# A change to a kernel

A Trainium2 kernel in Tile. Each change is traced through the code before it is run; then its result is given, and at the end why.

## The inputs

The reference program's inputs, by name, type and shape:

~~~text
x: float32 [8, 256, 128]
ctx_512: float32 [8, 1601, 64]
L0_xattn_Wq: float32 [128, 128]
L0_xattn_bq: float32 [128]
L0_xattn_Wk: float32 [64, 128]
L0_xattn_bk: float32 [128]
L0_xattn_Wv: float32 [64, 128]
L0_xattn_bv: float32 [128]
L0_xattn_Wo: float32 [128, 128]
L0_xattn_bo: float32 [128]
L0_ffn_gamma1: float32 [128]
L0_ffn_Wq: float32 [128, 128]
L0_ffn_bq: float32 [128]
L0_ffn_Wdown: float32 [128, 64]
L0_ffn_bdown: float32 [64]
L0_ffn_Wup: float32 [64, 256]
L0_ffn_bup: float32 [256]
L0_ffn_Wo: float32 [128, 128]
L0_ffn_bo: float32 [128]
L0_ffn_gamma2: float32 [128]
L0_ffn_Wg: float32 [128, 8]
L0_ffn_bg: float32 [8]
L0_ffn_We: float32 [8, 128, 128]
L1_xattn_Wq: float32 [128, 1024]
L1_xattn_Wk: float32 [64, 1024]
L1_xattn_Wv: float32 [64, 1024]
L1_xattn_Wo: float32 [1024, 128]
L1_xattn_bo: float32 [128]
L1_ffn_w1: float32 [512, 128]
L1_ffn_conv_w: float32 [512, 1, 3]
L1_ffn_conv_b: float32 [512]
L1_ffn_w2: float32 [128, 512]
L2_xattn_Wq: float32 [128, 128]
L2_xattn_bq: float32 [128]
L2_xattn_Wk: float32 [64, 128]
L2_xattn_bk: float32 [128]
L2_xattn_Wv: float32 [64, 128]
L2_xattn_bv: float32 [128]
L2_ffn_macro_w: float32 [128, 4]
L2_ffn_micro_w: float32 [4, 128, 2]
L2_ffn_gate_w: float32 [8, 128, 256]
L2_ffn_up_w: float32 [8, 128, 256]
L2_ffn_down_w: float32 [8, 256, 128]
L3_xattn_Wq: float32 [128, 128]
L3_xattn_Wkv: float32 [256, 64]
L3_xattn_Wo: float32 [128, 128]
L3_ffn_gate_w: float32 [32, 128]
L3_ffn_gate_bias: float32 [32]
L3_ffn_w_gate: float32 [32, 64, 128]
L3_ffn_w_up: float32 [32, 64, 128]
L3_ffn_w_down: float32 [32, 128, 64]
L3_ffn_sh_gate: float32 [128, 128]
L3_ffn_sh_up: float32 [128, 128]
L3_ffn_sh_down: float32 [128, 128]
~~~

## The kernel

This version passes the check below. Parts that the changes do not touch are left out, as marked.

~~~python
from contextlib import ExitStack, contextmanager
import concourse.bass as bass
import concourse.tile as tile
from concourse import mybir
from concourse.masks import make_identity
from concourse._compat import with_exitstack
F32 = mybir.dt.float32
F32R = mybir.dt.float32r
AF = mybir.ActivationFunctionType
ALU = mybir.AluOpType
AX = mybir.AxisListType
P = 128
# ... lines 13 to 15 left out
LQ = 256
# ... lines 17 to 22 left out
KW = LK + 1
RING = 4
# ... lines 25 to 27 left out
def decoder_kernel(ctx: ExitStack, tc: tile.TileContext, a: dict, out: bass.AP):
    nc = tc.nc
    PS = bass.MemoryType.PSUM
# ... lines 31 to 35 left out
    ps = {}
    big = {}
    @contextmanager
    def psum(**bufs):
        with ExitStack() as es:
            for n, k in bufs.items():
                ps[n] = es.enter_context(tc.tile_pool(name=f"ps_{n}", bufs=k, space=PS))
            yield
            ps.clear()
    def pm():
        return ps["m"].tile([P, 512], F32, tag="m", name="pm")
    def po():
        return ps["o"].tile([P, 512], F32, tag="o", name="o")
    def ps2(name):
        return ps["s"].tile([P, 2, 512], F32, tag="s", name=name)
# ... lines 51 to 175 left out
        pt = pm()
# ... lines 177 to 179 left out
        pt = pm()
# ... lines 181 to 232 left out
    def refine(pool, r, x, name, eng=nc.gpsimd):
        t = pool.tile([P, x.shape[-1]], F32, tag=name, name=name)
        for _ in range(3):
# ... lines 236 to 260 left out
    class Scratch:
        SAME = dict(f0_h2="f0_h", f0_h2T="f0_hT", f0_mixT="f0_q", f0_y2="f0_dT", f0_mixed="f0_yb")
        def __init__(self, tiles):
            self.tiles = tiles
            self.free = [n for _, n in tiles]
            self.at = {}
        def tile(self, shape, dt, tag=None, name=None, bufs=None):
            n = 1
            for x in shape[1:]:
                n *= x
            tag = self.SAME.get(tag or name, tag or name)
            if tag not in self.at:
                i = min((i for i in range(len(self.free)) if self.free[i] >= n), key=lambda i: self.free[i])
                self.at[tag] = i, self.tiles[i][1] - self.free[i], n
                self.free[i] -= n
            i, at, room = self.at[tag]
            assert n <= room
            t = self.tiles[i][0][0:shape[0], at:at + n]
            if len(shape) > 2:
                axes = " ".join(f"a{x}" for x in range(len(shape) - 1))
                t = t.rearrange(f"p ({axes}) -> p {axes}", **{f"a{x}": v for x, v in enumerate(shape[1:])})
            return t
# ... lines 283 to 288 left out
    def wide(layers, before, extra):
        with ExitStack() as es:
            one = es.enter_context(tc.tile_pool(name="wi1", bufs=1))
            two = es.enter_context(tc.tile_pool(name="wi2", bufs=2))
            es.enter_context(psum(s=4, t=2, o=1, m=1))
            es.enter_context(tc.manual_schedule())
            A = [one.tile([P, n, 2, DC], F32, name=f"A{l}") for l, (n, _) in enumerate(layers)]
            B = [one.tile([P, n, D], F32, name=f"B{l}") for l, (n, _) in enumerate(layers)]
            bias = {}
            ct, v, y, yT, q, own = {}, {}, {}, {}, {}, {}
            def load_batch(k):
                ct[k] = two.tile([P, KW], F32R, tag="ct", name="ct")
                nc.sync.dma_start(out=ct[k].bitcast(F32), in_=ctd[k[1]])
# ... lines 302 to 304 left out
            bp = es.enter_context(tc.tile_pool(name="before", bufs=1))
# ... lines 306 to 338 left out
            def scores(n, c):
                k, h, j = jobs[n]
                st[n, c] = ps["s"].tile([P, 512], F32, tag="s", name="st")
                at, w = 512 * c, min(512, KW - 512 * c)
                for i in range(2):
                    nc.tensor.matmul(st[n, c][:, 0:w], lhsT=q[k, h][i][:, j * P:(j + 1) * P],
                                     rhs=ct[k][:, at:at + w], start=(i == 0), stop=(i == 1))
            def maximum(n, c):
# ... lines 347 to 349 left out
                if c == 3:
                    shift = ls[n][:, 4:5]
                    nc.vector.tensor_reduce(shift, ls[n][:, 0:4], AX.X, ALU.max, negate=True)
                    k, _, j = jobs[n]
# ... lines 354 to 363 left out
            def turn(n, i):
                t = ps["t"].tile([P, 512], F32, tag="t", name="t")
                p = turned[n, i] = two.tile([P, 512], F32, tag="pt", name="pt", bufs=5)
# ... lines 367 to 389 left out
            def project(n):
                (l, _), h, j = jobs[n]
                nc.tensor.matmul(o[n][:, P:P + D], lhsT=tail[n], rhs=B[l][:, h, :], start=True, stop=True)
            def add(n):
                (_, b), h, j = jobs[n]
# ... lines 395 to 414 left out
            with tc.tile_pool(name="fold", bufs=2) as fp:
# ... lines 416 to 427 left out
            for n, (_, h, j) in enumerate(jobs):
# ... lines 429 to 461 left out
    def maps1(two, A, B):
# ... lines 463 to 465 left out
        def turn(k):
# ... lines 467 to 469 left out
            pt = ps["t"].tile([P, 512], F32, tag="t", name="t")
# ... lines 471 to 481 left out
            made[k] = wqT, mk, mv
        def products(k):
            wqT, mk, mv = made.pop(k)
            pa, pb = pm(), po()
            nc.tensor.matmul(pa[:, 0:hb * DC], lhsT=wqT, rhs=mk.rearrange("p h c -> p (h c)"), start=True, stop=True)
            for h in range(hb):
                nc.tensor.matmul(pb[:, h * D:(h + 1) * D], lhsT=mv[:, h, :, :].rearrange("p s c -> p (s c)"),
                                 rhs=big["1"][1][:, k, :], start=True, stop=True)
            pv = pa[:, 0:hb * DC].rearrange("p (h c) -> p h c", c=DC)
            for s in range(2):
                nc.vector.tensor_scalar(A[:, hb * k:hb * k + hb, s, :], pv, DC ** -0.5, None, ALU.mult)
            nc.scalar.copy(B[:, hb * k:hb * k + hb, :], pb[:, 0:hb * D].rearrange("p (h f) -> p h f", f=D))
        n = 8
        return [lambda k=k: (k < n and turn(k), k and products(k - 1)) for k in range(n + 1)]
    def maps2(one, two, A, B, bias):
        wqT, wkT = (two.tile([P, P], F32, name=f"m2_{n}") for n in ("wqT", "wkT"))
        def queries():
            flip(wqT, w2q)
        def keys():
            pt = pm()
            for s in range(2):
                nc.tensor.transpose(pt[:, s * DC:(s + 1) * DC], w2k, ident[0:DC, 0:DC])
            nc.scalar.copy(wkT, pt[:, 0:P])
        def fold():
            pt = pm()
            nc.tensor.matmul(pt[:, 0:P], lhsT=wqT, rhs=wkT, start=True, stop=True)
            nc.vector.tensor_copy(A.rearrange("p h s c -> p (h s c)"), pt[:, 0:P])
            nc.vector.tensor_copy(B[:, 0, :], w2v)
        def biases():
            bqs = two.tile([P, P], F32, name="bqs")
            nc.vector.tensor_scalar(bqs, ones, b2q, None, ALU.mult)
            out = one.tile([P, 3], F32, name="biases")
            pt = pm()
            for i, (m, x) in enumerate(((wkT, b2q), (wqT, b2k), (bqs, b2k))):
                nc.tensor.matmul(pt[:, i:i + 1], lhsT=m, rhs=x, start=True, stop=True)
            nc.vector.tensor_copy(out, pt[:, 0:3])
            bias[1] = tuple(out[:, i:i + 1] for i in range(3))
        return [queries, keys, fold, biases]
    def narrow(wq, wkT, wvT, wo, bq, bk, bv, bo, first, after=None, last=None):
        scale = 8 ** -0.5
        with ExitStack() as es:
            one = es.enter_context(tc.tile_pool(name="na1", bufs=1))
            two = es.enter_context(tc.tile_pool(name="na2", bufs=2))
            es.enter_context(psum(m=3, s=4, o=1))
            es.enter_context(tc.manual_schedule())
            def bank():
                return ps["s"].tile([P, 512], F32, tag="s", name="st")
            PIECES = [(at, min(512, LK - at)) for at in range(0, LK, 512)]
            K = [[one.tile([P, KW], F32R, tag=f"K{i}{t}", name=f"K{i}{t}") for t in range(2)] for i in range(RING)]
            Q = [[one.tile([P, LQ], F32R, tag=f"Q{i}{t}", name=f"Q{i}{t}") for t in range(2)] for i in range(RING)]
            V = [one.tile([P, NC * 2 * D + 32], F32, tag=f"V{i}", name=f"V{i}") for i in range(2)]
            M = [one.tile([P, QT, 32], F32R, tag=f"M{i}", name=f"M{i}") for i in range(2)]
            y, yT, ct, raw, khl, qhl, od, sums, rs, ot, stats = ({} for _ in range(11))
            def load_raw(b):
                if first:
                    raw[b] = two.tile([P, NC, DC], F32, tag="raw", name="raw", bufs=1)
                    load_context(raw[b], b)
            def load_ct(b):
                ct[b] = one.tile([P, KW], F32R, name="ct")
                if not first:
                    for at, _ in PIECES if b == 0 else [(0, 0)]:
                        w = min(512, KW - at) if b == 0 else KW
                        nc.sync.dma_start(out=ct[b][:, at:at + w].bitcast(F32), in_=ctd[b][:, at:at + w])
            load_raw(0)
            load_ct(0)
            wk, wv = one.tile([P, P], F32, name="wk2"), one.tile([P, P], F32, name="wv2")
            wkT(bank, wk)
            wvT(bank, wv)
            for t in K[0]:
                nc.gpsimd.memset(t.bitcast(F32), 1.0)
            nc.gpsimd.memset(V[0], 1.0)
            if first:
                load_rest()
                s0 = layernorm_all(one, [0])
            wkh, wkl, wvh, wvl = (one.tile([P, P], F32R, name=n) for n in ("wkh", "wkl", "wvh", "wvl"))
            zero = one.tile([16, LQ], F32R, name="zero")
            nc.vector.memset(zero.bitcast(F32), 0.0)
            for t in Q[0]:
                nc.vector.memset(t.bitcast(F32), 0.0)
            bqs, bout = None, None
# ... lines 562 to 567 stand in the diff
                    c0, c1 = at // P, -(-(at + w) // P)
                    n = nat[at] = two.tile([P, 4, 2, DC], F32R, tag="nat", name="nat")
                    m = P if c1 < NC else LAST
                    dst, src = n[0:m, 0:c1 - c0, :, :], raw[b][0:m, c0:c1, :]
                    if ahead:
                        nc.scalar.copy(dst[:, :, 0, :], src)
                        nc.vector.tensor_tensor(dst[:, :, 1, :], src, dst[:, :, 0, :].bitcast(F32), ALU.subtract)
                    else:
                        nc.gpsimd.tensor_copy(dst[:, :, 0, :], src)
                        nc.gpsimd.tensor_tensor(dst[:, :, 1, :], src, dst[:, :, 0, :].bitcast(F32), ALU.subtract)
                def turn(at, w):
                    pt = bank()
                    c0 = at // P
                    for c in range(c0, -(-(at + w) // P)):
                        m = P if c < NC - 1 else LAST
                        nc.tensor.transpose(pt[:, c * P - at:c * P - at + m],
                                            nat[at][0:m, c - c0, :, :].rearrange("p s d -> p (s d)").bitcast(F32),
                                            ident[0:m, 0:m])
                    nc.scalar.copy(ct[b][:, at:at + w], pt[:, 0:w])
                    if at + w == LK:
                        nc.scalar.copy(ct[b][:, LK:KW], pt[:, w - 1:w])
                        nc.sync.dma_start(out=ctd[b], in_=ct[b].bitcast(F32))
                return ([lambda at=at, w=w: cut(at, w) for at, w in PIECES],
                        [lambda at=at, w=w: turn(at, w) for at, w in PIECES])
            def make_k(b, ahead=False):
                kh, kl = khl[b] = [one.tile([P, KW], F32R, name=n) for n in ("kh", "kl")]
                def part(at, w):
                    pt = bank()
                    for i, u in enumerate((wkh, wkl)):
                        nc.tensor.matmul(pt[:, 0:w], lhsT=u, rhs=ct[b][:, at:at + w], start=(i == 0), stop=(i == 1))
                    hi, lo = kh[:, at:at + w], kl[:, at:at + w]
                    if ahead:
                        if bk is None:
                            split(hi, lo, pt[:, 0:w])
                        else:
                            split_biased(hi, lo, pt[:, 0:w], bk)
                        return
                    k = two.tile([P, 512], F32, tag="k", name="k")
                    if bk is None:
                        nc.scalar.copy(k[:, 0:w], pt[:, 0:w])
                    else:
                        nc.scalar.activation(k[:, 0:w], pt[:, 0:w], AF.Identity, bias=bk, scale=1.0)
                    nc.gpsimd.tensor_copy(hi, k[:, 0:w])
                    nc.gpsimd.tensor_tensor(lo, k[:, 0:w], hi.bitcast(F32), ALU.subtract)
                return [lambda at=at, w=min(512, KW - at): part(at, w) for at, _ in PIECES]
            def make_y(b, ahead=False):
                mean, rstd = stats[b]
                y[b] = two.tile([P, QT, D], F32, tag="ln_y", name="ln_y")
                for j in range(QT):
                    (nc.vector if ahead else nc.gpsimd).tensor_scalar(
                        y[b][:, j, :], X[b][:, j, :], mean[:, j:j + 1], rstd[:, j:j + 1], ALU.subtract, ALU.mult)
            def add_bias(b):
                if bo is not None:
                    nc.gpsimd.tensor_tensor(X[b], X[b], bout[:, None, :].to_broadcast([P, QT, D]), ALU.add)
            def turn_y(b):
                pt = bank()
                for j in range(QT):
                    nc.tensor.transpose(pt[:, j * P:(j + 1) * P], y[b][:, j, :], ident)
                yT[b] = one.tile([P, LQ], F32, name="yT")
                nc.scalar.copy(yT[b], pt[:, 0:LQ])
            def make_q(b, ahead=False):
                pt = bank()
                nc.tensor.matmul(pt[:, 0:LQ], lhsT=wq, rhs=yT[b], start=True, stop=True)
                q = one.tile([P, LQ], F32, name="q")
                if bqs is None:
                    nc.scalar.activation(q, pt[:, 0:LQ], AF.Copy, scale=scale)
                else:
                    nc.scalar.activation(q, pt[:, 0:LQ], AF.Identity, bias=bqs, scale=scale)
                hi, lo = qhl[b] = [two.tile([P, LQ], F32R, tag=n, name=n) for n in ("qh", "ql")]
                if ahead:
                    split(hi, lo, q)
                else:
                    nc.gpsimd.tensor_copy(hi, q)
                    nc.gpsimd.tensor_tensor(lo, q, hi.bitcast(F32), ALU.subtract)
            def make_v(b, ahead=False):
                def part(at, w):
                    pt = bank()
                    c0, c1 = at // P, -(-(at + w) // P)
                    m = P if c1 < NC else LAST
                    for c in range(c0, c1):
                        for i, u in enumerate((wvh, wvl)):
                            nc.tensor.matmul(pt[0:m, (c - c0) * P:(c - c0 + 1) * P],
                                             lhsT=ct[b][:, c * P:c * P + m], rhs=u,
# ... lines 651 to 654 left out
            def place_keys(n, t, at=0, w=KW, engines=(nc.sync,)):
                b, i = divmod(n, 4)
                src = slice(32 * i + 16 * t, 32 * i + 16 * t + 16)
                for r in range(4):
                    engines[r % len(engines)].dma_start(
                        out=K[n % RING][t][r:P:8, at:at + w].bitcast(F32),
# ... lines 661 to 671 left out
            def maxima(n):
                mx = two.tile([P, QT, 4, 4], F32, tag="mx", name="mx", bufs=3)
                last = KW - 1536
                def pair(t, js, at, w):
                    k, q = K[n % RING][t], Q[n % RING][t]
# ... lines 677 to 686 left out
                def shift():
                    m = two.tile([P, QT, 4], F32, tag="mxn", name="mxn")
                    nc.vector.tensor_reduce(m, mx, AX.X, ALU.max, negate=True)
                    mq = M[n % 2].rearrange("p j (h s) -> p j h s", s=8)
                    nc.vector.tensor_copy(mq[:, :, :, 0], m)
                    nc.vector.tensor_tensor(mq[:, :, :, 1], m, mq[:, :, :, 0].bitcast(F32), ALU.subtract)
                order = [(j, at) for at in (0, 512, 1024) for j in range(QT)]
                return [f for t in range(2) for f in
                        (*(lambda j=j, t=t, at=at: pair(t, (j,), at, 512) for j, at in order),
                         lambda t=t: pair(t, range(QT), 1536, last))], shift
            def place_shift(n):
                pt = bank()
                for j in range(QT):
                    nc.tensor.transpose(pt[0:32, j * P:(j + 1) * P], M[n % 2][:, j, :].bitcast(F32), ident)
                st = two.tile([32, LQ], F32, tag="st32", name="st32")
                nc.scalar.copy(st, pt[0:32, 0:LQ])
                for t in range(2):
                    nc.sync.dma_start(out=Q[n % RING][t][4:P:8, :].bitcast(F32), in_=st[16 * t:16 * t + 16, :])
            def finish(b):
                def invert(x):
                    if x == 0:
                        rs[b] = one.tile([P, LQ], F32, name="rs")
                        ot[b] = one.tile([P, LQ], F32, name="ot")
                    at = slice(x * P, (x + 1) * P)
                    nc.vector.reciprocal(rs[b][:, at], sums[b][:, at])
                    nc.gpsimd.tensor_tensor(ot[b][:, at], od[b][:, at], rs[b][:, at], ALU.mult)
                def project():
                    pt = bank()
                    for j in range(QT):
                        nc.tensor.matmul(pt[:, j * D:(j + 1) * D], lhsT=ot[b][:, j * P:(j + 1) * P], rhs=wo,
                                         start=True, stop=True)
                    nc.vector.tensor_tensor(X[b], pt[:, 0:QT * D].rearrange("p (j d) -> p j d", d=D), X[b], ALU.add)
                return [lambda: invert(0), lambda: invert(1), project]
            def left():
                parts = [("ct", one, KW, 1), ("k", two, 512, 2), ("k", two, 512, 2)]
                if first:
                    parts += [("raw", two, NC * DC, 1), ("nat", two, 512, 2), ("nat", two, 512, 2)]
                return Scratch([(pool.tile([P, n], F32, tag=t, name=f"left_{t}", bufs=bufs), n)
                                for t, pool, n, bufs in parts])
            units = NB * 4
            if first:
                stats[0] = tuple(x[:, 0, :] for x in s0)
                make_y(0, True)
                turn_y(0)
            else:
                yT[0] = y0T
            make_q(0, True)
            if first:
                cuts, turns = make_ct(0, True)
                cuts[0]()
                for x in range(len(cuts)):
                    if x + 1 < len(cuts):
                        cuts[x + 1]()
                    turns[x]()
            split(wkh, wkl, wk)
            split(*(t.rearrange("p (a d b) -> p a d b", d=8, b=2) for t in (wvh, wvl)),
                  wv.rearrange("p (a b d) -> p a d b", b=2, d=8))
            k0, *ks = make_k(0, True)
            k0()
            place_keys(0, 0, 0, 512)
            place_queries(0, 0)
            for f in ks:
                f()
            place_keys(0, 0, 512, KW - 512, (nc.sync, nc.scalar))
            place_keys(0, 1, engines=(nc.sync, nc.scalar))
            place_queries(0, 1)
            for f in make_v(0, True):
                f()
            load_raw(1)
            for pair in K[1:]:
                for t in pair:
                    nc.gpsimd.memset(t.bitcast(F32), 1.0)
            for pair in Q[1:]:
                for t in pair:
                    nc.gpsimd.memset(t.bitcast(F32), 0.0)
            for t in M:
                nc.vector.memset(t.bitcast(F32), 0.0)
            for n in (1, 2):
                for t in range(2):
                    place(n, t)
# ... lines 767 to 772 stand in the diff
                if i == 8:
# ... lines 774 to 779 stand in the diff
                nc.vector.tensor_scalar(bvr, ones, bv, None, ALU.mult)
                pt = bank()
                nc.tensor.matmul(pt[:, 0:D], lhsT=bvr, rhs=wo, start=True, stop=True)
                nc.vector.tensor_tensor(bout, pt[:, 0:D], bo, ALU.add)
            for b in range(2):
                add_bias(b)
            rest = layernorm_all(one, range(2, NB))
            for b in range(2, NB):
                stats[b] = tuple(x[:, b - 2, :] for x in rest)
            load_ct(1)
            if first:
# ... lines 791 to 797 stand in the diff
            per = 2 * steps
            tasks = {}
            def plan(m):
                pairs, shift = maxima(m)
                first_, last_ = max(0, per * (m - 2) + DONE), per * (m - 1) + DONE
                for x, f in enumerate(pairs):
                    tasks.setdefault(first_ + (last_ - first_) * x // len(pairs), []).append(f)
                tasks[last_ - 1].append(shift)
            plan(1)
            for n in range(units):
                b, i = divmod(n, 4)
                v = V[b % 2]
                if n + 2 < units:
                    plan(n + 2)
                beside = []
                if n + 3 < units:
                    beside += [((0.0, 0.25)[t], lambda t=t: place(n + 3, t)) for t in range(2)]
                beside.append((0.3, lambda: load_later(3)))
                if n + 1 < units:
                    beside.append(((DONE + 1) / per, lambda: place_shift(n + 1)))
                if b + 1 < NB and i == 0:
                    beside += zip((0.0, 0.2, 0.5, 0.65, 0.8, 1.0),
                                  (lambda: turn_y(b + 1), lambda: make_q(b + 1), *make_k(b + 1)))
                if b + 1 < NB and i == 1:
                    beside += zip((0.2, 0.4, 0.6, 0.8), make_v(b + 1))
                if b and i == 2:
                    beside += zip((0.2, 0.35, 0.6), finish(b - 1))
                if b + 2 < NB and i == 2:
                    load_ct(b + 2)
                    if first:
                        cuts, turns = make_ct(b + 2)
                        beside += zip((0.0, 0.0, 0.4, 0.6), cuts)
                        beside += zip((0.3, 0.5, 0.7, 0.9), turns)
                if b + 3 < NB and i == 3:
                    beside.append((0.0, lambda: load_raw(b + 3)))
                if b + 2 < NB and i == 3:
                    beside.append((0.5, lambda: (make_y(b + 2), add_bias(b + 2))))
                if after is not None and n >= AFTER:
                    if n == AFTER:
                        late = after(left(), bank)
                    beside += [((x - per * (n - AFTER)) / per, lambda x=x: run([late[x]], EARLY + LATE))
                               for x in late if x // per == n - AFTER]
                beside.sort(key=lambda x: x[0])
                if i == 0:
                    od[b] = two.tile([P, LQ], F32, tag="od", name="od")
                    sums[b] = two.tile([P, LQ], F32, tag="sums", name="sums")
                cell = {}
                def score(p, t, e):
                    k, q = K[n % RING][t], Q[n % RING][t]
                    cs = range(2 * p, min(2 * p + 2, NC))
                    m = P if cs[-1] < NC - 1 else LAST
                    st = [bank().rearrange("p (j q) -> p j q", q=LQ) for g in range(2)]
                    for j, c in enumerate(cs):
                        for g in range(2):
                            r = slice(64 * g, 64 * g + 64)
                            nc.tensor.matmul(st[g][0:m, j, :], lhsT=k[r, c * P:c * P + m], rhs=q[r, :],
                                             start=True, stop=True)
                    for g in range(2):
                        nc.scalar.activation(e[0:m, 2 * t + g, 0:len(cs), :], st[g][0:m, 0:len(cs), :], AF.Exp)
                def values(c, e, cell=cell, i=i, v=v, b=b):
                    if c == 0:
                        cell["o"] = ps["o"].tile([P, LQ], F32, tag="o", name="ov")
                    m = P if c < NC - 1 else LAST
                    for g in range(4):
                        h = 4 * i + g
                        at = 2 * D * c + 32 * (h // 2) + 2 * (h % 2)
                        nc.tensor.matmul(cell["o"][32 * g:32 * g + 32, :], lhsT=v[0:m, at:at + 32],
                                         rhs=e[0:m, g, c % 2, :], start=(c == 0), stop=(c == NC - 1))
                    if c == NC - 1:
                        os = two.tile([P, LQ], F32, tag="os", name="os")
                        nc.scalar.copy(os, cell["o"])
                        at = slice(32 * i, 32 * i + 32)
                        nc.sync.dma_start(out=od[b][at, :], in_=os[0:P:4, :])
                        nc.sync.dma_start(out=sums[b][at, :], in_=os[1:P:4, :])
                for p in range(steps):
# ... lines 873 to 878 stand in the diff
                            beside.pop(0)[1]()
                        for f in tasks.pop(per * n + 2 * p + t, []):
                            f()
                    before = [lambda c=c, e=e, values=values: values(c, e)
                              for c in range(2 * p, min(2 * p + 2, NC))]
            *inverses, project = finish(NB - 1)
            for f in before + inverses:
                f()
            if last is not None:
                last(bank)
            project()
    def attn0():
        def dup(name):
            def load(pb, t):
                for i in range(2):
                    nc.sync.dma_start(out=t[i * DC:(i + 1) * DC, :], in_=a[name])
            return load
        narrow(w0q, dup("L0_xattn_Wk"), dup("L0_xattn_Wv"), w0o, b0q, b0k, b0v, b0o, True, first_ffn0)
    F0_AT = {0: 0, 1: 4, 2: 6, 3: 11, 4: 13, 5: 15, 6: 16, 10: 39, 11: 41, 12: 42, 17: 68, 18: 70, 19: 72, 20: 76,
             21: 77, 22: 79, 23: 80, 24: 82, 25: 83}
    for i in range(8):
        F0_AT[6 + (i + 1) * 0.1] = 17 + (5 * i) // 2
        F0_AT[12 + (i + 1) * 0.1] = 43 + 3 * i
    def first_ffn0(p, bank):
        return {F0_AT[k]: step for k, step in ffn0(p, 0, bank).items()}
    def first_block3(p, bank):
        return {per: step for per, step in zip(range(52, 84, 2), first_block(p, routing3, bank))}
    FEW = 4
    HERE = 2
    def attn3(p):
        def flipped(i):
            def make(pb, t):
                pt = pb()
                nc.tensor.matmul(pt[:, 0:P], lhsT=w3kv[:, i, :, :].rearrange("p s d -> p (s d)"), rhs=ident,
                                 start=True, stop=True)
                nc.vector.tensor_copy(t, pt[:, 0:P])
            return make
        w3qT, w3oT = (p.tile([P, P], F32, name=n) for n in ("w3qT", "w3oT"))
        few = p.tile([P, 2, FEW, P], F32, name="few")
        act = p.tile([P, HERE, T * P], F32, name="act3")
        for i in range(2):
            nc.sync.dma_start(out=few[:, i, :, :], in_=w3d[i][:, 0:FEW, :])
        def begin(bank):
            for c in range(HERE):
                hidden_columns(few[:, 0, c, :], few[:, 1, c, :], yT0, bank(), bank(), act[:, c, :])
        with psum(m=2):
            flip(w3qT, w3q)
            flip(w3oT, w3o)
        narrow(w3qT, flipped(0), flipped(1), w3oT, None, None, None, None, False, first_block3, begin)
        return few, act
    def ffn0(p, b, bank=pm):
        H, HD, E = 16, 8, 8
        scale = HD ** -0.5
        t = {}
        def tile_(name, shape):
            t[name] = p.tile(shape, F32, tag=f"f0_{name}", name=f"f0_{name}")
            return t[name]
        def both(n):
            return [slice(j * n, (j + 1) * n) for j in range(QT)]
        def turn(name):
            pt = t["pt"] = bank()
            for j, to in enumerate(both(P)):
                nc.tensor.transpose(pt[:, to], t[name][:, j, :], ident)
        def tokens_times(name, w, n):
            pt = t["pt"] = bank()
            for at, to in zip(both(P), both(n)):
                nc.tensor.matmul(pt[:, to], lhsT=t[name][:, at], rhs=w, start=True, stop=True)
        def plus(name, n, other):
            nc.vector.tensor_tensor(tile_(name, [P, QT, n]), t["pt"][:, 0:QT * n].rearrange("p (j d) -> p j d", d=n),
                                    other, ALU.add)
        def rows_of(v, n):
            return v[:, None, :].to_broadcast([P, QT, n])
        def squares(name):
            sq, ss = tile_("sq", [P, D]), tile_("ss", [P, QT])
            for j in range(QT):
                nc.scalar.activation(sq, t[name][:, j, :], AF.Square, accum_out=ss[:, j:j + 1])
        def mean_square():
            nc.vector.tensor_scalar(t["ss"], t["ss"], 1.0 / D, 1e-6, ALU.mult, ALU.add)
            t["rs"] = guess(p, t["ss"], "f0_rs")
        def scaled(name, to):
# ... lines 959 to 971 left out
            nc.tensor.matmul(t["pt"][0:64, 0:LQ], lhsT=wdn, rhs=t["hT"], start=True, stop=True)
# ... lines 973 to 1034 left out
            nc.tensor.matmul(t["pt"], lhsT=t["h2T"][:, j * P:(j + 1) * P],
                             rhs=wfe[:, 4 * i:4 * i + 4, :].rearrange("d e f -> d (e f)"), start=True, stop=True)
# ... lines 1037 to 1044 left out
                nc.vector.scalar_tensor_tensor(X[b][:, j, :], t["pt"][:, e * D:(e + 1) * D],
                                               t["gate"][:, j, 4 * i + e:4 * i + e + 1], X[b][:, j, :],
                                               ALU.mult, ALU.add)
# ... lines 1048 to 1092 left out
        pt = pm()
# ... lines 1094 to 1109 left out
                nc.tensor.transpose(t["pt"][:, c * P:(c + 1) * P], w[:, c, :], ident)
# ... lines 1111 to 1148 left out
                nc.tensor.transpose(t["pt"][:, j * P:(j + 1) * P], t["y"][:, j, :], ident)
# ... lines 1150 to 1157 left out
                nc.tensor.matmul(t["pt"][:, x * LQ:(x + 1) * LQ], lhsT=w1r[:, 2 * i + x, :], rhs=t["yT"],
                                 start=True, stop=True)
# ... lines 1160 to 1183 left out
                nc.tensor.transpose(t["pt"][:, c * P:(c + 1) * P], t["h"][:, c, j * P:(j + 1) * P], ident)
# ... lines 1185 to 1191 left out
                nc.tensor.transpose(t["pt"][:, c * P:(c + 1) * P], t["r"][:, j, c * P:(c + 1) * P], ident)
# ... lines 1193 to 1200 left out
                    nc.tensor.matmul(t["pt"][:, j * D:(j + 1) * D], lhsT=t["rT"][:, j, c * P:(c + 1) * P],
                                     rhs=w2T[:, c, :], start=(c == 0), stop=(c == 3))
        def done():
            for j in range(QT):
                nc.vector.scalar_tensor_tensor(X[b][:, j, :], t["pt"][:, j * D:(j + 1) * D], t["sc"][:, 1, j:j + 1],
                                               X[b][:, j, :], ALU.mult, ALU.add)
# ... lines 1207 to 1220 left out
        at = {27 + i: [step] for i, step in enumerate(ffn1_weights())}
# ... lines 1222 to 1321 left out
    def first_block(p, routing, bank=pm):
        h = p.tile([P, T, P], F32, name="halves")
        gen = prepare(p, 0, routing, h, dict(yT=yT0, combT=combT0), bank, among=True)
        return [dict(dve=lambda: nc.vector.memset(h, 0.0))] + [dict(pe=lambda: next(gen, None)) for _ in range(16)]
# ... lines 1326 to 1350 left out
        pt = bank()
# ... lines 1352 to 1358 left out
        pt = bank()
# ... lines 1360 to 1378 left out
        pt = bank()
# ... lines 1380 to 1409 left out
    def experts(routing, wg, wu, wd, sel, shared, few=None, begun=None):
        W = T * P
        LAG = 6
        with ExitStack() as es:
            one = es.enter_context(tc.tile_pool(name="exw", bufs=1))
# ... lines 1415 to 1430 left out
            def hidden(k, c):
                g, u, _, _ = chunks[c]
# ... lines 1433 to 1462 left out
            for i in range(total + LAG + 2):
# ... lines 1464 to 1467 left out
                if 0 <= i - LAG < total:
                    k, c = jobs[i - LAG]
                    if c == 0:
                        for _ in ahead:
# ... lines 1472 to 1539 left out
    with tc.tile_pool(name="big", bufs=1) as big["pool"]:
# ... lines 1541 to 1543 left out
    with tc.tile_pool(name="w3", bufs=1) as p3:
        begun = attn3(p3)
        with tc.tile_pool(name="big3", bufs=1) as big["pool"]:
# ... lines 1547 to 1565 left out
~~~

## The check

Each version is built for the chip and then run in the instruction-level simulator with its race detector on. The run must end, and the outputs must be finite and agree with the reference within bounds. A version can fail by a data race, a semaphore race, a deadlock, NaN or inf, wrong values, a read of memory that it has not written, or a refusal by the build. The simulator fills memory that was never written with NaN and refuses most reads of bytes that still belong to an earlier tile. Tile gives a tile its slot at its first write; tiles of one tag take their slots in the order in which the code first writes them, while other ready work may be reordered; a deadlock over slots is found when the kernel is built.

## Change 1, to the kernel above

~~~diff
--- before.py
+++ after.py
@@ -562,6 +562,10 @@
             if bq is not None:
                 bqs = one.tile([P, 1], F32, name="bqs")
                 nc.vector.tensor_scalar(bqs, bq, scale, None, ALU.mult)
+            def spare(n):
+                pt = ps["o"].tile([P, LQ], F32, tag="o", name="ov")
+                for _ in range(n):
+                    nc.tensor.matmul(pt, lhsT=wkh, rhs=ct[0][:, 0:LQ], start=True, stop=True)
             def make_ct(b, ahead=False):
                 nat = {}
                 def cut(at, w):
@@ -767,6 +771,8 @@
             pairs, shift = maxima(0)
             for i, f in enumerate(pairs):
                 f()
+                if i >= 8:
+                    spare(2)
                 if i == 3:
                     mean, rstd, invert = layernorm_all(one, [1], True)
                     stats[1] = mean[:, 0, :], rstd[:, 0, :]
@@ -774,6 +780,7 @@
                     invert()
                     make_y(1)
             shift()
+            spare(7)
             place_shift(0)
             if bo is not None:
                 bvr, bout = one.tile([P, P], F32, name="bvr"), one.tile([P, D], F32, name="bout")
@@ -791,7 +798,10 @@
                 for f, g in zip(*make_ct(1)):
                     f()
                     g()
+                    spare(4)
                 load_raw(2)
+            else:
+                spare(12)
             nc.gpsimd.memset(V[1], 1.0)
             before = []
             steps = (NC + 1) // 2
@@ -873,6 +883,8 @@
                     e = two.tile([P, 4, 2, LQ], F32, tag="e", name="e")
                     for t in range(2):
                         score(p, t, e)
+                        if n == p == 0:
+                            spare(6)
                         if before:
                             before.pop(0)()
                         while beside and (beside[0][0] * 2 * steps < 2 * p + t + 1 or p * t == steps - 1):
~~~

### Trace

1. The hunks, in diff order:
- `spare(n)`: a new [P, 256] F32 tile of pool `o`, tag "o", and n matmuls with `lhsT=wkh, rhs=ct[0][:, 0:LQ]`. The tile is never read.
- `spare(2)` in the first maxima loop, for i >= 8.
- `spare(7)` between `shift()` and `place_shift(0)`.
- `spare(4)` after each `f(); g()` of `make_ct(1)`, when `first`; otherwise `spare(12)`.
- `spare(6)` after each `score(p, t, e)` while n == p == 0, so two calls.

2. Are the operands legal? `wkh` is [P, P] F32R and `ct[0]` is [P, KW] F32R, the pair that `make_k` feeds to `nc.tensor.matmul`. The output is 256 fp32 columns, 1 KiB in one PSUM bank, with `start=True` on every matmul, so each overwrites. `split(wkh, wkl, wk)` and the filling of `ct[0]` are written before the first call. No new operand is illegal or unwritten.

3. Does tag "o" conflict? `psum(m=3, s=4, o=1)` makes 8 banks and the added tile uses the existing "o" slot. Spare tiles follow one another on TensorE. The attention tile `ov` is first written by `values(0, ...)`, popped from `before`. At n=0, p=0 `before` is `[]`; the first pop is at p=1, after both `spare(6)` calls. This slot closes: no `ov` is open when a spare is written.

4. How long does `ct[0]` now live? `ct[b] = one.tile([P, KW], F32R, name="ct")` comes from `one`, with bufs=1. `left()` takes tag "ct" of that same pool with one buffer as scratch, which agrees with one shared slot. So `ct[0]` and `ct[1]` are the same bytes in turn. Without the change, the printed readers of `ct[0]` are `make_k(0)` and `make_v(0)`, both before `load_ct(1)`. The first two call sites of `spare` also precede `load_ct(1)`, so they are harmless.

5. The `make_ct(1)` loop. `load_ct(1)` with `first` only names the tile. The first write is in `turn(0, 512)`: `nc.scalar.copy(ct[b][:, at:at + w], pt[:, 0:w])`. That needs the slot of `ct[0]`, whose release depends on all its accessors. Is there a later accessor? Yes: the `spare(4)` right after, those after later turns, and both `spare(6)` calls in unit 0. So ScalarE's copy into `ct[1]` must wait for matmuls that the code issues afterwards.

6. Can TensorE reach those matmuls? `KW - 1536` is the last width, and the pieces start at 0, 512, 1024 and 1536: four turns (the exact LK is in a line left out). Each turn takes `bank()`, tag "s", four slots, and is freed only by its ScalarE copy. All four transposes can be issued with the four slots, since `nat` is freed by the transposes themselves, and the `spare(4)` calls between need only slot "o". The loop alone would not close a cycle if engines go on independently.

7. Unit 0 follows. `score(0, 0, e)` takes two more banks by `bank()`. The four "s" slots hold pieces 0 to 3 of `make_ct(1)`, whose copies wait for the release of `ct[0]`. That release waits for `spare(6)`, which the code places after the score matmuls on TensorE. The chain: score waits for an "s" slot; the slot waits for `scalar.copy` into `ct[1]`; the copy waits for `ct[0]`; `ct[0]` waits for `spare(6)`; `spare(6)` stands behind score. The cycle closes if TensorE keeps code order under `tc.manual_schedule()`.

8. Could the spare matmuls be moved ahead of score? They have no data dependence on it, so a scheduler that moves ready work could lift them. The body of `manual_schedule` is not printed; its name suggests code order is kept. With three pieces instead of four, score's second bank would still find no free slot, so the count does not save it.

9. The `first=False` call: `load_ct(1)` issues the DMA into `ct[1]` on `nc.sync` before `spare(12)` and `spare(6)`. The DMA waits for them and holds up later `nc.sync` transfers. Unit 0's keys and shift were placed before it, so TensorE still reaches the spares. This call is not the first failure.

10. Could the late reads meet `ct[1]`'s data instead? The release counts every accessor of `ct[0]`, so the slot is not handed over early; stale reads and races are less likely than a stall. The fault met first is the slot cycle on tag "ct" in the first `narrow`, found while building. The remaining doubt is only whether spares may be reordered ahead of the scores. The forecast is a deadlock.

Verdict before the run: it deadlocks (chance of passing: 10 in 100).

### Result

The version deadlocked.

~~~text
DeadlockException: Deadlock detected!
Tile ct_595 (needed by I-604, InstTensorCopy from kernel.py::590) is waiting for a slot of tag 'ct' (without tag= or offset=, a tile's tag is its name) of pool 'na1' (bufs=1); all of that tag's slots are held by ct_195.
Tile st_662 (needed by I-664, InstMatmult from kernel.py::863) is waiting for a slot of tag 's' of pool 'ps_s' (bufs=4); all of that tag's slots are held by st_599, st_613, st_627, st_641.
If the tiles on a line above must be live at the same time, raise bufs= for their tag or give some of them another tag.
  line 1575, in kernel: nc = build({n: v.shape for n, v in inputs.items()})
  line 1568, in build: with tile.TileContext(nc) as tc:
~~~

## Trying a fix

Steps 5 to 7 found this cycle: I-604's `ct_595` waits for `ct_195`, and I-664's `st_662` for the four held `st` banks. `spare` must read something that outlives `load_ct(1)`; `K[0][0]` keeps its own slot and is not refilled during unit 0, so every spare call can stay.

~~~diff
--- before.py
+++ after.py
@@ -566,5 +566,5 @@
                 pt = ps["o"].tile([P, LQ], F32, tag="o", name="ov")
                 for _ in range(n):
-                    nc.tensor.matmul(pt, lhsT=wkh, rhs=ct[0][:, 0:LQ], start=True, stop=True)
+                    nc.tensor.matmul(pt, lhsT=wkh, rhs=K[0][0][:, 0:LQ], start=True, stop=True)
             def make_ct(b, ahead=False):
                 nat = {}
~~~

No reader of `ct[0]` is left after `make_v(0)`, so the copies into `ct[1]` free their banks and both scores proceed. `K[0][0]` is F32R, filled with 1.0 on all partitions and then with keys before any spare call. It is next refilled for unit 4, after unit 0. The remaining risk is the handover of the unread "o" tile to `ov`, which looks like plain TensorE order; no memory is added. Chance of passing: 90 in 100.

The patched version passed the check.

The pass confirms that `ct[0]` was the operand at fault and that the unread "o" tiles hand over to `ov`; it was not run on a chip. The patch cures the fault and keeps all the spare matmuls, giving up only their operand: they now read keys, so the refill of `K[0][0]` also follows them, as it already followed the scores. `K[0][1]`, of the same width, would serve too.

## Why change 1 failed

The rule is how Tile reuses memory: a tile's slot passes on only after all accessors of that tile, including those that the code writes after the next tile of the tag. Before the change the printed reads of `ct[0]` all came before `load_ct(1)`, so the copies into `ct[1]` waited for nothing behind them on TensorE, and each freed its bank in turn.

On a chip. The build stops while the instructions are being ordered, so no program exists and nothing reaches a chip.

The trace in hindsight. Steps 5 to 7 decided it, and they hold.

Step 4, "the printed readers of `ct[0]` are `make_k(0)` and `make_v(0)`", is false: `nc.sync.dma_start(out=ctd[b], in_=ct[b].bitcast(F32))` in `turn` reads it too. That also precedes `load_ct(1)`, so the conclusion stands.

Step 6 rested on the left-out LK; the four held st tiles confirm four turns. Step 8 rested on the unprinted `manual_schedule`; the deadlock shows that the spares were not lifted past score. Step 9, on the `first=False` call, was not tested with the old operand; the patched version passes with that call in it. Step 3's view of tag "o" agrees with that pass.

To carry over. When added instructions read an existing tile, find the tag and bufs of that tile and check whether any of them comes in the code after the first write of the tile that takes its slot. If so, check whether the instructions before them on their queue wait for that write, be it for its data or for a slot that is freed only after it.
